# A change to a kernel

A Trainium2 kernel in raw Bass. Each change is traced through the code before it is run; then its result is given, and at the end why.

## The inputs

From the reference program:

~~~python
kernel_name = 'mk_xattn_seq_d2_seqx_r4_a7b5fe'
~~~

The reference program's inputs, by name, type and shape:

~~~text
x: float32 [16, 128, 512]
ctx_2048: float32 [16, 128, 512]
mask_1x1xSxS2_fc1: float32 [1, 1, 128, 128]
mask_Bx1xSxS2_ff1: float32 [16, 1, 128, 128]
mask_BxS2_bf1: bool [16, 128]
L0_xattn_ln1_s: float32 [512]
L0_xattn_ln1_b: float32 [512]
L0_xattn_w_qkv: float32 [512, 1536]
L0_xattn_b_qkv: float32 [1536]
L0_xattn_w_ao: float32 [512, 512]
L0_xattn_b_ao: float32 [512]
L0_xattn_ln2_s: float32 [512]
L0_xattn_ln2_b: float32 [512]
L0_xattn_w_q: float32 [512, 512]
L0_xattn_b_q: float32 [512]
L0_xattn_w_kv: float32 [512, 1024]
L0_xattn_b_kv: float32 [1024]
L0_xattn_w_co: float32 [512, 512]
L0_xattn_b_co: float32 [512]
L0_xattn_ln3_s: float32 [512]
L0_xattn_ln3_b: float32 [512]
L0_xattn_w1: float32 [512, 2048]
L0_xattn_b1: float32 [2048]
L0_xattn_w2: float32 [2048, 512]
L0_xattn_b2: float32 [512]
L1_xattn_Wq: float32 [512, 512]
L1_xattn_Wk: float32 [512, 512]
L1_xattn_Wv: float32 [512, 512]
L1_xattn_Wo: float32 [512, 512]
L1_xattn_ln_gamma: float32 [512]
L1_xattn_ln_beta: float32 [512]
L1_xattn_gate: float32 [1]
~~~

## The kernel

This version passes the check below. Parts that the changes do not touch are left out, as marked.

~~~python
from collections import namedtuple
from contextlib import ExitStack
import concourse.bass as bass
from concourse import mybir
NB, T, H = 16, 128, 512
NH, HD = 16, 32
KC = H // 128
GB = 2
GT = GB * T
NG = NB // GB
FF = 4 * H
NPAIR = FF // 256
# ... lines 13 to 17 left out
A, B, D = 0, 1, 2
# ... lines 19 to 31 left out
Step = namedtuple("Step", "phase b prev ends units fill weight ahead")
# ... lines 33 to 38 left out
def attention_steps(phase):
    steps = []
    for b in range(NB):
        odd, q = b % 2, b // 2
        fill, units = None, [None] * 3
# ... lines 44 to 59 left out
        if b < 12 or (phase == A and b < 14):
            units = [(phase, q + 1, 3 * odd + i) for i in range(3)]
        elif phase == A:
            units = [(B, 0, 3 * odd + i) for i in range(3)]
        elif b < 14:
            units = [(phase, 7, (0, 4)[odd]), (phase, 7, (1, 5)[odd]), None]
        elif phase == B:
            units = [None, (phase, 7, (2, 3)[odd]), None]
        else:
            units = [(phase, 7, (2, 3)[odd]), None, None]
        weight = None if phase == D or (phase == B and b >= 14) else (b // 4 + (4, 8)[phase], b % 4)
        steps.append(Step(phase, b, b > 0 or phase == B, b > 1 or phase == B, units, fill, weight, None))
    return steps
STEPS = [attention_steps(p) for p in (A, B, D)]
for _p in (A, B, D):
    _next = STEPS[_p][1:] + (STEPS[B][:1] if _p == A else [])
    STEPS[_p] = [s._replace(ahead=n.fill) for s, n in zip(STEPS[_p], _next)] + STEPS[_p][len(_next):]
FILLS = ([ln_fill(0, 0, 0), ln_fill(0, 1, 1)] + [s.fill for p in (A, B) for s in STEPS[p] if s.fill]
         + [mlp_fill(q) for q in range(1, NG)] + [ln_fill(3, 0, 1), raw_fill(D, 0, 0), ln_fill(3, 1, 1)]
         + [s.fill for s in STEPS[D] if s.fill])
BEFORE = dict(zip(FILLS[1:], FILLS))
STEP_FILLS = ({s.fill for p in (A, B, D) for s in STEPS[p] if s.fill} | {ln_fill(3, 1, 1)}) - {FILLS[2]}
CHUNKS = [(u, c) for u in (2, 0, 1, 3) for c in range(KC)]
CHUNKS += [_s.weight for _s in STEPS[A] + STEPS[B] if _s.weight]
# ... lines 84 to 101 left out
for _s in STEPS[A] + STEPS[B]:
# ... lines 103 to 113 left out
for _p in (A, B, D):
    if _p == D:
        _ORDER += [(D, 0, n) for n in range(6)]
    _ORDER += [u for s in STEPS[_p] for u in s.units if u]
HALF_COUNT = {u: n + 1 for n, u in enumerate(_ORDER)}
PLACE = {u: n for p in (A, B, D) for s in STEPS[p] for n, u in enumerate(s.units) if u}
# ... lines 120 to 130 left out
def build(nc, x, enc, mask_a, mask_b, mask_d, weights, columns, rows, gate, ident_in, out):
# ... lines 132 to 134 left out
    with ExitStack() as ctx:
# ... lines 136 to 168 left out
        ps = ctx.enter_context(nc.psum_tensor("psum", [128, 8, 512], f32))
        S_BANK, F_BANK, T_BANK, U_BANK = 0, 2, 4, 6
        spread = nc.dram_tensor("row_sums_spread", (4, KC * T), f32, kind="Internal").ap()
        xs = [x] + [nc.dram_tensor(f"stream{n}", (NB * T, H), f32, kind="Internal").ap() for n in (1, 2, 3)] + [out]
# ... lines 173 to 200 left out
        s_rc = sem("row_sums_out")
# ... lines 202 to 209 left out
        s_th = sem("tanh")
        s_wlod = sem("w_lo_by_dve")
        s_stat = sem("ln_statistics")
        s_xhat = sem("normalised")
        s_fhi = sem("fill_hi")
        s_rlo = sem("raw_fill_lo")
        s_mba = sem("mask_bias_of_a")
        s_mb = sem("mask_bias_made")
        s_mb2 = sem("mask_bias_inf")
        s_masked = sem("masked")
        s_max = sem("row_max")
        s_rt = sem("row_sum_inverse")
        s_rq = sem("last_row_sum_inverse")
        s_scaled = sem("last_rows_scaled")
        s_cx = sem("ctx_normalised")
        s_ptd = sem("probT_by_dve")
        s_clo = sem("ctx_lo")
        s_v = sem("v_out")
        s_x = sem("stream_updated")
        s_in = sem("tanh_argument")
        s_gy = sem("gelu_twice")
        s_ghi = sem("gelu_hi")
        s_glo = sem("gelu_lo")
        s_power = sem("minus_half_set")
        s_rstd0 = sem("ln_rstd_of_first_tile")
        s_wlo = sem("w_lo")
        s_rstd = sem("ln_rstd")
        s_flo = sem("fill_lo")
        s_biased = sem("biased")
        s_resb = sem("residual_plus_bias")
        heads = lambda v: v.rearrange("p (h n) -> p h n", n=T)
        hidden_x, hidden_w = (v[:, :, :, :].rearrange("p g c n -> p (g c n)") for v in (qT, kT))
        hx = lambda n: hidden_x[:, 512 * (n % 4):512 * (n % 4) + 512]
        hw = lambda n: hidden_w[:, 512 * (n % 4):512 * (n % 4) + 512]
        slot_of = lambda unit: unit % SLOTS
# ... lines 245 to 251 stand in the diff
            return F_BANK if fill in STEP_FILLS else T_BANK
        def source(fill):
            if fill.ln is None:
                return enc if fill.phase == B else xs[3]
            return (x, xs[1], xs[2], enc)[fill.ln]
        def bias_row(name):
            return rows[ROW[name]:ROW[name] + 1, :].to_broadcast([128, H])
        def sp_program():
            def load_tiles(fill):
                was = BEFORE.get(fill)
                for t in range(GB):
                    if was:
                        if was.ln is None:
                            sp.wait_ge(s_fr, 2 * was.n + t + 1)
                        else:
                            sp.wait_ge(s_flo, 2 * was.n + t + 1)
                    dst = lnx[:, t, :]
                    src = source(fill)[bass.ds(fill.q * GT + t * T, T), :]
                    sp.dma_start(dst, src).then_inc((s_rawx if fill.ln is None else s_lnx)[t], 16)
            def load_chunk(chunk):
                buf, n = STAGE_OF[chunk]
                if n > 1:
                    was = STAGED[buf][n - 2]
                    if was in LO_COUNT_DVE:
                        sp.wait_ge(s_wlod, LO_COUNT_DVE[was])
                    else:
                        sp.wait_ge(s_wlo, LO_COUNT[was])
                sp.dma_start(raw[:, buf, :], weights[chunk[0], chunk[1], :, :]).then_inc(s_raw[buf], 16)
            def load_residual(slot, n, stream, row):
                if n > 0:
                    sp.wait_ge(s_store[slot], 16 * n)
                sp.dma_start(res[:, slot, :], xs[stream][bass.ds(row * T, T), :]).then_inc(s_res[slot], 16)
            def store_residual(slot, count, stream, row):
                sp.wait_ge(s_x, count)
                sp.dma_start(xs[stream][bass.ds(row * T, T), :], res[:, slot, :]).then_inc(s_store[slot], 16)
# ... lines 287 to 310 left out
            def step(st):
                g = item(st)
                if st.ends and g not in (2, 34):
                    store_stream(g - 3)
                if st.ends:
# ... lines 316 to 322 left out
                if st.prev:
# ... lines 324 to 347 left out
            for st in STEPS[A]:
# ... lines 349 to 353 left out
            for st in STEPS[B]:
# ... lines 355 to 394 left out
            load_tiles(STEPS[D][0].fill)
            for st in STEPS[D]:
# ... lines 397 to 404 left out
        def pe_program():
            def half_out(phase, q, n):
                name, half = HALVES[phase][n]
                if name != "v":
                    pe.wait_ge(s_qk, qk_count(phase, q, n))
                elif phase == D:
                    pe.wait_ge(s_va, 2 * q + half + 1)
                else:
                    pe.wait_ge(s_v, 16 * phase + 2 * q + half + 1)
            def project(phase, q, n, bank, parts=(0, 1)):
                name, half = HALVES[phase][n]
                unit = UNITS[phase][name]
                slot = slot_of(unit)
                buf = q % 2 if phase == A else int((name == "q") == (phase == B))
                if 0 in parts:
                    last = half if name == "v" else 1
                    if phase == A:
                        pe.wait_ge(s_flo, 2 * ln_fill(0, q, 0).n + last + 1)
                    elif phase == B and name != "q":
                        pe.wait_ge(s_rlo, 2 * raw_fill(B, q, 0).n + last + 1)
                    elif phase == B:
                        pe.wait_ge(s_flo, 2 * ln_fill(1, q, 0).n + last + 1)
                    elif name != "q":
                        pe.wait_ge(s_flo, 2 * ln_fill(3, q, 0).n + last + 1)
                    else:
                        pe.wait_ge(s_rlo, 2 * raw_fill(D, q, 0).n + last + 1)
                    if q == 0:
                        if (unit, KC - 1) in LO_COUNT_DVE:
                            pe.wait_ge(s_wlod, LO_COUNT_DVE[unit, KC - 1])
                        else:
                            pe.wait_ge(s_wlo, LO_COUNT[unit, KC - 1])
                        if unit == 1:
                            pe.wait_ge(s_wlod, LO_COUNT_DVE[1, 1])
                for part in parts:
                    if name == "v":
                        tok = slice(T * half, T * half + T)
                        for c in range(2 * part, 2 * part + 2):
                            for i, (a, w) in enumerate(((xhi, whi), (xhi, wlo), (xlo, whi))):
                                mm = pe.matmul(ps[:, bank, :], a[:, buf, c, tok], w[:, slot, c, :],
                                               start=c == 0 and i == 0, stop=c == KC - 1 and i == 2)
                    else:
                        o = slice(128 * (2 * half + part), 128 * (2 * half + part) + 128)
                        for c in range(KC):
                            for i, (w, a) in enumerate(((whi, xhi), (whi, xlo), (wlo, xhi))):
                                mm = pe.matmul(ps[:, bank, GT * part:GT * part + GT], w[:, slot, c, o], a[:, buf, c, :],
                                               start=c == 0 and i == 0, stop=c == KC - 1 and i == 2)
                if 1 in parts:
                    mm.then_inc(s_half, 1)
            def scores(g, before):
# ... lines 454 to 456 left out
                    pe.wait_ge(s_masked, 2 * g)
                if before:
                    fill_out(before)
                if g == 32:
                    pe.wait_ge(s_x, 48)
                tk = slice(T * half, T * half + T)
                for c in range(KC):
                    for j in range(4):
                        r = slice(32 * j, 32 * j + 32)
                        mm = pe.matmul(ps[:, S_BANK + j, T * c:T * c + T], qT[r, gp, c, tk], kT[r, gp, c, tk],
                                       start=True, stop=True)
                mm.then_inc(s_scores, 1)
            def fill_out(fill):
                if fill.ln is None:
                    pe.wait_ge(s_rlo, 2 * fill.n + 2)
                else:
                    pe.wait_ge(s_y, fill.n + 1)
            def transpose_prob(g, c, before):
                bank = T_BANK + c % 2
                if g == 47:
                    pe.wait_ge(s_scaled, c + 1)
                else:
                    pe.wait_ge(s_exp, 4 * g + c + 1)
                if c >= 2:
                    if c % 2 == 0:
                        pe.wait_ge(s_pta, 2 * g + 1)
                    else:
                        pe.wait_ge(s_ptd, 2 * g + 1)
                elif before:
                    fill_out(before)
                else:
                    pe.wait_ge(s_cx, 2 * (g - 1) + c + 1)
                for j in range(4):
# ... lines 490 to 503 stand in the diff
            def times_v(g):
                phase, q, gp, half = g // 16, (g % 16) // 2, (g // 2) % 2, g % 2
                pe.wait_ge(s_pta, 2 * g + 2)
                pe.wait_ge(s_ptd, 2 * g + 2)
                if phase == D:
                    pe.wait_ge(s_va, 2 * q + half + 1)
                else:
                    pe.wait_ge(s_v, 16 * phase + 2 * q + half + 1)
                for c in range(KC):
                    for j in range(4):
                        h = 4 * c + j
                        mm = pe.matmul(ps[32 * j:32 * j + 32, T_BANK + c // 2, T * c:T * c + T], vv[:, gp, half, h * HD:h * HD + HD],
                                       prob[:, g % 2, T * h:T * h + T], start=True, stop=True)
                    mm.then_inc(s_pv, 1)
            def fill_transpose(fill, before):
                if fill == ln_fill(3, 1, 1):
                    pe.wait_ge(s_x, 32 + 2 * (NG - 1))
                elif fill in STEP_FILLS:
                    pe.wait_ge(s_masked, 2 * before + 2)
                elif isinstance(before, Fill):
                    fill_out(before)
                elif before is not None:
                    pe.wait_ge(s_cx, 2 * before + 2)
                for t in range(GB):
                    if fill.ln is None:
                        pe.wait_ge(s_rawx[t], 16 * (fill.n + 1))
                    else:
                        pe.wait_ge(s_xhat, 2 * fill.n + t + 1)
                    for c in range(KC):
                        mm = pe.transpose(ps[:, fill_bank(fill) + t, 128 * c:128 * c + 128], lnx[:, t, 128 * c:128 * c + 128], ident[:, :])
                    mm.then_inc(s_fr if fill.ln is None else s_ft, 1)
            def project_out(g):
                slot = slot_of(UNITS[g // 16]["o"])
# ... lines 537 to 547 left out
            def w1(p, halves=(0, 1)):
                g, jp = divmod(p, NPAIR)
                unit, bank, gp = W1_UNIT[jp // 2], U_BANK + hidden_bank(p), (g + 1) % 2
# ... lines 551 to 564 left out
                    mm.then_inc(s_h, 1)
            def w2(p):
                g, j = divmod(p, NPAIR)
                unit, gb = W2_UNIT[j // 2], gelu_buffer(p)
                slot = slot_of(unit)
                pe.wait_ge(s_glo, p + 1)
                if g == 0 and j % 2 == 0:
                    pe.wait_ge(s_wlo, LO_COUNT[unit, KC - 1])
                for t in range(GB):
                    acc = 2 * (1 - g % 2) + t
                    if j == 0:
                        if g == 0:
                            pe.wait_ge(s_masked, 64)
                        elif g > 1:
                            pe.wait_ge(s_x, 32 + 2 * (g - 2) + t + 1)
                    n = 0
                    for e in range(2):
                        tok = slice(GT * e + T * t, GT * e + T * t + T)
                        for a, w in ((chi, whi), (chi, wlo), (clo, whi)):
                            mm = pe.matmul(ps[:, acc, :], a[:, gb, tok], w[:, slot, 2 * (j % 2) + e, :],
                                           start=j == 0 and n == 0, stop=j == NPAIR - 1 and n == 5)
                            n += 1
                mm.then_inc(s_w2, 1)
            def w1_bank_free(p):
                if p == 0:
                    half_out(B, 7, 4)
                elif p < 5:
                    pe.wait_ge(s_hx, p)
                elif p == 5:
                    pe.wait_ge(s_x, 32)
                else:
                    pe.wait_ge(s_hx, p - 1)
            def step(i, st):
                phase, b = st.phase, st.b
# ... lines 599 to 604 stand in the diff
                    scores(g, ln_fill(3, 1, 1))
                else:
                    scores(g, was.fill if was and was.fill in STEP_FILLS else None)
# ... lines 608 to 614 stand in the diff
                if st.prev:
                    row_sums(g - 1)
                    transpose_prob(g - 1, 0, {1: FILLS[2], 33: raw_fill(D, 0, 0)}.get(g))
# ... lines 618 to 625 stand in the diff
                    transpose_prob(g - 1, 2, None)
# ... lines 627 to 633 stand in the diff
                    half_out(*st.units[1])
                    project_out(g - 2)
            def last_steps_of_b():
                for b in (14, 15):
# ... lines 638 to 643 stand in the diff
                    transpose_prob(g - 1, 0, None)
                    transpose_prob(g - 1, 1, None)
                    row_sums_out(g - 1)
                    project(*unit, U_BANK + 1)
                    transpose_prob(g - 1, 2, None)
                    transpose_prob(g - 1, 3, None)
                    w1_bank_free(2 * b - 27)
                    w1(2 * b - 27)
                    half_out(*unit)
                    project_out(g - 2)
                times_v(30)
                w2(0)
                row_sums(31)
                transpose_prob(31, 0, None)
                transpose_prob(31, 1, None)
                row_sums_out(31)
                project_out(30)
                transpose_prob(31, 2, None)
                transpose_prob(31, 3, None)
                w1_bank_free(4)
                w1(4)
                times_v(31)
                w2(1)
                project_out(31)
# ... lines 668 to 678 stand in the diff
                row_sums_out(45)
                project_out(44)
                times_v(45)
                scores(47, None)
                half_out(D, 7, 2)
                project(D, 7, 3, U_BANK)
                row_sums(46)
                transpose_prob(46, 0, None)
                transpose_prob(46, 1, None)
                row_sums_out(46)
                project_out(45)
                transpose_prob(46, 2, None)
                transpose_prob(46, 3, None)
                times_v(46)
                transpose_prob(47, 0, None)
                transpose_prob(47, 1, None)
                half_out(D, 7, 3)
                project_out(46)
                transpose_prob(47, 2, None)
                transpose_prob(47, 3, None)
                times_v(47)
                project_out(47)
            def warm_up(times):
                for k in range(times):
                    pe.transpose(ps[:, U_BANK + 1, 128 * (k % 4):128 * (k % 4) + 128], ident[:, :], ident[:, :])
            def first_values():
                def product(t, a, w, c, first, last):
                    return pe.matmul(ps[:, U_BANK + t, :], a[:, 0, c, T * t:T * t + T], w[:, 2, c, :], start=first, stop=last)
                for t in range(GB):
                    pe.wait_ge(s_fhi, t + 1)
                    for c in range(KC):
                        if t == 0:
                            pe.wait_ge(s_whi, HI_COUNT[2, c])
                        product(t, xhi, whi, c, c == 0, False)
# ... lines 713 to 730 left out
            half_out(A, 0, 4)
            project(A, 0, 0, U_BANK)
            half_out(A, 0, 5)
            project(A, 0, 1, U_BANK + 1)
            fill_transpose(FILLS[1], FILLS[0])
            half_out(A, 0, 0)
            project(A, 0, 2, U_BANK)
            half_out(A, 0, 1)
            project(A, 0, 3, U_BANK + 1)
            for phase in (A, B):
                for i, st in enumerate(STEPS[phase]):
                    if phase == A and i == 0:
                        half_out(A, 0, 2)
                        half_out(A, 0, 3)
# ... lines 745 to 764 left out
            project(D, 0, 0, U_BANK)
            w2(NG * NPAIR - 1)
            pe.wait_ge(s_hx, NG * NPAIR)
            project(D, 0, 1, U_BANK + 1)
            fill_transpose(ln_fill(3, 1, 1), None)
            for n in range(2, 6):
                half_out(D, 0, n - 2)
                project(D, 0, n, U_BANK + n % 2)
            half_out(D, 0, 4)
            half_out(D, 0, 5)
            for i, st in enumerate(STEPS[D]):
# ... lines 776 to 778 left out
        def act_program():
# ... lines 780 to 800 left out
            def qk_out(phase, q, n):
                name, half = HALVES[phase][n]
                gp, bank = q % 2, U_BANK + unit_bank(phase, q, n)
# ... lines 804 to 818 left out
            def v_out(q, n):
                half = HALVES[D][n][1]
                bank = U_BANK + unit_bank(D, q, n)
                turn = 16 + q
                act.wait_ge(s_half, half_count(D, q, n))
                act.wait_ge(s_pv, 4 * (2 * (turn - 2) + half + 1))
                act.activation(vv[:, q % 2, half, :], ps[:, bank, :], ACT.Copy).then_inc(s_va, 1)
            def half_out(phase, q, n):
                if HALVES[phase][n][0] != "v":
                    qk_out(phase, q, n)
                elif phase == D:
                    v_out(q, n)
# ... lines 831 to 844 left out
            def row_sums_out(g):
                act.wait_ge(s_r, g + 1)
                if g:
                    act.wait_ge(s_rst, 16 * g)
                act.activation(rsumT[:, :], ps[0:NH, row_sum_bank(g), 0:T], ACT.Copy).then_inc(s_rc, 1)
# ... lines 850 to 877 left out
                for t in range(GB):
                    src = ps[:, fill_bank(fill) + t, :].rearrange("p (c n) -> p c n", c=KC)
                    act.wait_ge(s_fr, 2 * fill.n + t + 1)
                    if t == 0:
                        inputs_free(fill)
                    act.activation(xhi[:, fill.buf, :, T * t:T * t + T], src, ACT.Copy).then_inc(s_rhi, 1)
            def fill_out(fill):
                if fill.ln is None:
                    fill_hi(fill)
                else:
                    fill_scale(fill)
            def tanh(p):
                act.wait_ge(s_in, p + 1)
                act.activation(hw(p), hw(p), ACT.Tanh, scale=GELU_A * GELU_C).then_inc(s_th, 1)
            def hidden_out(p):
                jp, bank = p % NPAIR, U_BANK + hidden_bank(p)
                act.wait_ge(s_h, p + 1)
                if p == 0:
                    act.wait_ge(s_scores, 30)
                elif p == 2:
                    act.wait_ge(s_scores, 32)
                elif p >= 4:
                    act.wait_ge(s_gy, p - 3)
                for e in range(2):
                    col = COL["b1"] + 2 * jp + e
                    ins = act.activation(hx(p)[:, GT * e:GT * e + GT], ps[:, bank, GT * e:GT * e + GT], ACT.Identity,
                                         bias=cols[:, col:col + 1])
                ins.then_inc(s_hx, 1)
                act.wait_ge(s_hx, p + 1)
                if p >= 4:
                    act.wait_ge(s_glo, p - 3)
                act.activation(hw(p), hx(p), ACT.Square).then_inc(s_sq, 1)
            def step(st):
                g = item(st)
# ... lines 912 to 934 stand in the diff
                if g == 1:
                    split(STEPS[A][0].weight)
                if st.weight and g:
                    split(st.weight)
            def last_steps_of_b():
                for b in (14, 15):
                    g = 16 + b
                    context_hi(g - 2, 0)
                    context_hi(g - 2, 1)
                    for chunk in LATE[b][:3]:
                        split(chunk)
                    row_sums_out(g - 1)
                    prob_out(g - 1, 0)
                    hidden_out(2 * b - 28)
                    exps(g, 0)
                    prob_out(g - 1, 2)
                    exps(g, 1)
                    hidden_out(2 * b - 27)
                    exps(g, 2)
                    exps(g, 3)
                    split(LATE[b][3])
                    tanh(b - 14)
                context_hi(30, 0)
                context_hi(30, 1)
                for chunk in LATE[NB][:2]:
                    split(chunk)
                row_sums_out(31)
                prob_out(31, 0)
                tanh(2)
                split(LATE[NB][2])
                prob_out(31, 2)
                split(LATE[NB][3])
                hidden_out(4)
                context_hi(31, 0)
                context_hi(31, 1)
            def last_steps_of_d():
                context_hi(44, 0)
                context_hi(44, 1)
                row_sums_out(45)
# ... lines 974 to 977 left out
                half_out(D, 7, 2)
# ... lines 979 to 982 left out
                row_sums_out(46)
                prob_out(46, 0)
                exps(47, 0)
                half_out(D, 7, 3)
# ... lines 987 to 991 left out
                exps(47, 3)
                prob_out(47, 0)
                prob_out(47, 2)
                context_hi(47, 0)
                context_hi(47, 1)
            act.wait_ge(s_power, 1)
            act.activation(gatec[:, 1:2], power[:, 0:1], ACT.Tanh).then_inc(s_table, 1)
            act.wait_ge(s_first, 32)
            for c in range(KC):
                split((2, c))
            act.wait_ge(s_ft, 2)
            for c in range(KC):
                cs = slice(128 * c, 128 * c + 128)
                ins = act.activation(lnx[:, 1, cs], ps[:, T_BANK + 1, cs], ACT.Identity,
                                     bias=cols[:, COL["ln1_b"] + c:COL["ln1_b"] + c + 1],
                                     scale=cols[:, COL["ln1_s"] + c:COL["ln1_s"] + c + 1])
            ins.then_inc(s_y, 1)
            for u in (0, 1):
                whole = prob[:, u, :].rearrange("p (c n) -> p c n", c=KC)
                act.wait_ge(s_start[u], 16)
                for c in range(KC):
                    act.activation(whi[:, u, c, :], whole[:, c, :], ACT.Copy).then_inc(s_whi, 1)
            half_out(A, 0, 0)
            half_out(A, 0, 1)
            fill_scale(FILLS[1])
            half_out(A, 0, 2)
            half_out(A, 0, 3)
            for c in range(KC):
                split((3, c))
            act.wait_ge(s_const, 48)
            act.wait_ge(s_table, 1)
            act.activation(gatec[:, 1:2], gatec[:, 0:1], ACT.Tanh).then_inc(s_tanh, 1)
            for phase in (A, B):
                for st in STEPS[phase]:
# ... lines 1026 to 1034 stand in the diff
                hidden_out(p)
                if jp == (5 if g == 0 else 4):
                    fill_scale(mlp_fill(g + 1) if g < NG - 1 else ln_fill(3, 0, 1))
                if (g, jp) == (0, 6):
                    for c in range(KC):
                        split((15, c))
                if g == NG - 1 and jp in LAST_SPLITS:
                    unit, c = LAST_SPLITS[jp]
                    split((unit, c))
                    split((unit, c + 1))
            fill_hi(raw_fill(D, 0, 0))
            tanh(NG * NPAIR - 1)
            half_out(D, 0, 0)
            half_out(D, 0, 1)
            fill_scale(ln_fill(3, 1, 1))
            for n in range(2, 6):
                half_out(D, 0, n)
            for c in range(KC):
                split((19, c))
            for st in STEPS[D]:
                if st.b < 14:
                    step(st)
            last_steps_of_d()
        def dve_program():
            def split(chunk):
                unit, c = chunk
                slot = slot_of(unit)
                buf, n = STAGE_OF[chunk]
                dve.wait_ge(s_whi, HI_COUNT[chunk])
                dve.tensor_tensor(wlo[:, slot, c, :], raw[:, buf, :], whi[:, slot, c, :].bitcast(f32),
                                  ALU.subtract).then_inc(s_wlod, 1)
            def statistics(fill):
                n = fill.n
                for t in range(GB):
# ... lines 1069 to 1146 left out
            def inverse_sums(g):
                par = g % 2
                dve.wait_ge(s_exp, 4 * g + 4)
                if g >= 2:
                    dve.wait_ge(s_r, g - 1)
                dve.reciprocal(rtotal[:, par, :].rearrange("p (j c) -> p c j", c=KC),
                               total[:, par, :].rearrange("p (c j) -> p c j", j=4)).then_inc(s_rt, 1)
# ... lines 1154 to 1166 left out
            def v_out(phase, q, n):
                name, half = HALVES[phase][n]
                if name != "v" or phase == D:
                    return
                bank = U_BANK + unit_bank(phase, q, n)
                turn = 8 * phase + q
                dve.wait_ge(s_half, half_count(phase, q, n))
                if turn >= 2:
                    dve.wait_ge(s_pv, 4 * (2 * (turn - 2) + half + 1))
                if phase == B and q == 0:
                    dve.wait_ge(s_row, 16)
                dve.tensor_tensor(vv[:, q % 2, half, :], ps[:, bank, :], brow[:, ROW_SLOT["AB"[phase] + "_v"], :],
                                  ALU.add).then_inc(s_v, 1)
            def stream(g):
                par = g % 2
                dve.wait_ge(s_o, g + 1)
                if g // 16 == D:
                    dve.wait_ge(s_res[par], 16 * (g // 2 + 1 + 8))
                    dve.scalar_tensor_tensor(res[:, par, :], ps[:, out_bank(g), :], gatec[:, 1:2], res[:, par, :],
                                             ALU.mult, ALU.add).then_inc(s_x, 1)
                else:
                    dve.wait_ge(s_resb, g + 1)
                    dve.tensor_tensor(res[:, par, :], ps[:, U_BANK + 1, :], res[:, par, :], ALU.add).then_inc(s_x, 1)
            def gelu_hi(p):
                dve.wait_ge(s_th, p + 1)
                dve.scalar_tensor_tensor(hw(p), hw(p), 1.0, hx(p), ALU.add, ALU.mult).then_inc(s_gy, 1)
                dve.wait_ge(s_gy, p + 1)
                if p == 3:
                    dve.wait_ge(s_o, 32)
                elif p in (1, 2):
                    dve.wait_ge(s_w2, p)
                elif p:
                    dve.wait_ge(s_w2, p - 1)
                dve.tensor_scalar(chi[:, gelu_buffer(p), :], hw(p), 0.5, None, ALU.mult).then_inc(s_ghi, 1)
            def gelu_lo(p):
                dve.wait_ge(s_ghi, p + 1)
                dve.scalar_tensor_tensor(clo[:, gelu_buffer(p), :], hw(p), 0.5, chi[:, gelu_buffer(p), :].bitcast(f32),
                                         ALU.mult, ALU.subtract).then_inc(s_glo, 1)
            def tanh_argument(p):
                dve.wait_ge(s_sq, p + 1)
                dve.scalar_tensor_tensor(hw(p), hw(p), 1.0 / GELU_A, hx(p), ALU.add, ALU.mult).then_inc(s_in, 1)
            def mlp_out(g):
                for t in range(GB):
                    dve.wait_ge(s_w2, NPAIR * (g + 1))
                    dve.wait_ge(s_resb, 32 + 2 * g + t + 1)
                    dve.tensor_tensor(res[:, t, :], ps[:, 2 * (1 - g % 2) + t, :], res[:, t, :], ALU.add).then_inc(s_x, 1)
            def scale_rows(g, quarter):
                par = g % 2
                hs = slice(4 * quarter, 4 * quarter + 4)
                P = heads(prob[:, par, 512 * quarter:512 * quarter + 512])
                dve.wait_ge(s_exp, 4 * g + quarter + 1)
                if quarter == 0:
                    dve.wait_ge(s_r, g - 1)
                dve.reciprocal(rtotal[:, par, hs], total[:, par, hs]).then_inc(s_rq, 1)
                dve.wait_ge(s_rq, quarter + 1)
                dve.tensor_tensor(P, P, rtotal[:, par, hs].unsqueeze(2).to_broadcast([128, 4, T]), ALU.mult).then_inc(s_scaled, 1)
            def step(st):
                phase, b, g = st.phase, st.b, item(st)
                if st.ends:
                    context(g - 2, 0)
# ... lines 1227 to 1234 stand in the diff
                    context_lo(g - 2, 1)
                if st.prev:
                    prob_out(g - 1, 1)
                v_out(*st.units[0])
                row_max(g, 0)
                if st.fill and st.fill.ln is None:
                    fill_split(st.fill)
                row_max(g, 1)
                if st.fill and st.fill.ln is not None:
                    fill_split(st.fill)
# ... lines 1245 to 1255 stand in the diff
                for b in (14, 15):
                    g = 16 + b
                    context(g - 2, 0)
                    context(g - 2, 1)
                    make_mask_bias(g)
                    mask_scores(g, 0)
                    mask_scores(g, 1)
                    inverse_sums(g - 1)
                    context_lo(g - 2, 0)
                    context_lo(g - 2, 1)
                    prob_out(g - 1, 1)
                    row_max(g, 0)
                    row_max(g, 1)
                    prob_out(g - 1, 3)
                    v_out(B, 7, b - 12)
                    if b == 15:
                        gelu_hi(0)
                        gelu_lo(0)
                    tanh_argument(b - 14)
                    stream(g - 2)
                context(30, 0)
                context(30, 1)
                inverse_sums(31)
                context_lo(30, 0)
                context_lo(30, 1)
                prob_out(31, 1)
                tanh_argument(2)
                gelu_hi(1)
                gelu_lo(1)
                stream(30)
                prob_out(31, 3)
                tanh_argument(3)
                context(31, 0)
                context(31, 1)
                context_lo(31, 0)
# ... lines 1291 to 1298 stand in the diff
                make_mask_bias(46)
                mask_scores(46, 0)
                row_max(46, 0)
                mask_scores(46, 1)
                row_max(46, 1)
                inverse_sums(45)
                context_lo(44, 0)
                context_lo(44, 1)
                prob_out(45, 1)
                prob_out(45, 3)
                make_mask_bias(47)
                stream(44)
                context(45, 0)
                context(45, 1)
                mask_scores(47, 0)
                row_max(47, 0)
                mask_scores(47, 1)
                row_max(47, 1)
                inverse_sums(46)
                context_lo(45, 0)
                context_lo(45, 1)
                prob_out(46, 1)
                scale_rows(47, 0)
                stream(45)
                prob_out(46, 3)
                scale_rows(47, 1)
                context(46, 0)
                context(46, 1)
                context_lo(46, 0)
                context_lo(46, 1)
                prob_out(47, 1)
                scale_rows(47, 2)
                scale_rows(47, 3)
                stream(46)
# ... lines 1333 to 1335 left out
                stream(47)
# ... lines 1337 to 1359 left out
            first_hi(0)
            for c in range(KC):
                if c == 2:
                    dve.wait_ge(s_y, 1)
                    first_hi(1)
                dve.wait_ge(s_raw[c], 16)
                dve.wait_ge(s_whi, HI_COUNT[2, c])
                dve.tensor_tensor(wlo[:, 2, c, :], raw[:, c, :], whi[:, 2, c, :].bitcast(f32), ALU.subtract).then_inc(s_wlod, 1)
            whole = prob[:, 0, :].rearrange("p (c n) -> p c n", c=KC)
            for c in range(KC):
                dve.wait_ge(s_whi, HI_COUNT[0, c])
                dve.wait_ge(s_start[0], 16)
                dve.tensor_tensor(wlo[:, 0, c, :], whole[:, c, :], whi[:, 0, c, :].bitcast(f32), ALU.subtract).then_inc(s_wlod, 1)
            dve.wait_ge(s_avrow, 16)
            v_out(A, 0, 4)
            v_out(A, 0, 5)
            statistics(FILLS[1])
            normalise(FILLS[1])
            whole = prob[:, 1, :].rearrange("p (c n) -> p c n", c=KC)
            dve.wait_ge(s_start[1], 16)
            for c in range(2):
                dve.wait_ge(s_whi, HI_COUNT[1, c])
                dve.tensor_tensor(wlo[:, 1, c, :], whole[:, c, :], whi[:, 1, c, :].bitcast(f32), ALU.subtract).then_inc(s_wlod, 1)
            dve.wait_ge(s_const, 48)
            dve.tensor_scalar(mbias[:, 0, :], msk[:, 0, :], 1.0, 10000.0, ALU.subtract, ALU.mult).then_inc(s_mba, 1)
            fill_split(FILLS[1])
            statistics(FILLS[2])
            normalise(FILLS[2])
            dve.wait_ge(s_tanh, 1)
            dve.wait_ge(s_wlo, LO_COUNT[1, KC - 1])
            for phase in (A, B):
                for st in STEPS[phase]:
                    if phase == A or st.b < 14:
                        step(st)
# ... lines 1394 to 1401 stand in the diff
                if jp == (6 if g == 0 else 5):
                    gelu_lo(p - 1)
                    tanh_argument(p)
                else:
                    tanh_argument(p)
                    gelu_lo(p - 1)
                fill = mlp_fill(g + 1) if g < NG - 1 else ln_fill(3, 0, 1)
                if jp == 1:
                    mlp_out(g - 1)
                if jp == 2:
                    statistics(fill)
                if jp == 3:
                    normalise(fill)
                if jp == (5 if g == 0 else 4):
                    fill_split(fill)
                if g == NG - 1 and jp in LAST_SPLITS:
                    unit, c = LAST_SPLITS[jp]
                    split((unit, c))
                    split((unit, c + 1))
            gelu_hi(NG * NPAIR - 1)
            gelu_lo(NG * NPAIR - 1)
            fill_split(raw_fill(D, 0, 0))
            statistics(ln_fill(3, 1, 1))
            mlp_out(NG - 1)
            normalise(ln_fill(3, 1, 1))
            fill_split(ln_fill(3, 1, 1))
            for st in STEPS[D]:
                if st.b < 14:
                    step(st)
            last_steps_of_d()
        def pool_program():
            def split(chunk):
                unit, c = chunk
                slot = slot_of(unit)
# ... lines 1436 to 1470 left out
            def step(st):
# ... lines 1472 to 1477 left out
                if st.ends and phase != D:
# ... lines 1479 to 1483 left out
                if g == 1:
                    split(STEPS[A][0].weight)
# ... lines 1486 to 1521 left out
            for phase in (A, B):
                for st in STEPS[phase]:
# ... lines 1524 to 1547 left out
            for st in STEPS[D]:
# ... lines 1549 to 1584 left out
~~~

## The check

Each version is built for the chip and then run in the instruction-level simulator with its race detector on. The run must end, and the outputs must be finite and agree with the reference within bounds. A version can fail by a data race, a semaphore race, a deadlock, NaN or inf, wrong values, a read of memory that it has not written, or a refusal by the build. The simulator fills memory that was never written with NaN and refuses most reads of bytes that still belong to an earlier tile.

## Change 1, to the kernel above

~~~diff
--- before.py
+++ after.py
@@ -245,7 +245,9 @@
         def item(st):
             return 16 * st.phase + st.b
         def row_sum_bank(g):
-            return U_BANK if g in (0, 32) else U_BANK + 1
+            return U_BANK if sums_late(g) else U_BANK + 1
+        def sums_late(g):
+            return g in (0, 28, 32, 44)
         def out_bank(g):
             return U_BANK if g == 47 else U_BANK + 1
         def fill_bank(fill):
@@ -490,14 +492,16 @@
                     s = T * (4 * c + j)
                     mm = pe.transpose(ps[:, bank, T * j:T * j + T], prob[:, g % 2, s:s + T], ident[:, :])
                 mm.then_inc(s_tr, 1)
+            def stream_out(g):
+                pe.wait_ge(s_x, g + 1 if g < 32 else g + 17)
             def row_sums(g):
                 pe.wait_ge(s_rt, g + 1)
-                if g in (0, 32):
-                    half_out(g // 16, 1, 3)
+                if sums_late(g):
+                    half_out(*STEPS[g // 16][g % 16 + 1].units[0])
                 elif g in (1, 33):
                     half_out(g // 16, 1, 4)
                 else:
-                    pe.wait_ge(s_x, g - 1 if g < 32 else g + 15)
+                    stream_out(g - 2)
                 pe.transpose(ps[0:NH, row_sum_bank(g), 0:T], rtotal[:, g % 2, :], ident[:, :]).then_inc(s_r, 1)
             def row_sums_out(g):
                 pe.wait_ge(s_rc, g + 1)
@@ -599,6 +603,7 @@
                 g = item(st)
                 steps = STEPS[phase]
                 was = steps[i - 1] if i else (STEPS[A][-1] if phase == B else None)
+                late = sums_late(g - 1)
                 if st.ends:
                     times_v(g - 2)
                 if g == 32:
@@ -608,7 +613,9 @@
                 if was and (was.units[2] or was.units[0]):
                     half_out(*(was.units[2] or was.units[0]))
                 project(*st.units[0], U_BANK)
-                if st.prev and not st.ends:
+                if late:
+                    if st.ends:
+                        stream_out(g - 3)
                     project(*st.units[1], U_BANK + 1)
                 if g == 0:
                     fill_transpose(st.fill, FILLS[1])
@@ -618,8 +625,8 @@
                     transpose_prob(g - 1, 1, {1: FILLS[2], 33: raw_fill(D, 0, 0)}.get(g))
                 if st.fill and g:
                     fill_transpose(st.fill, g)
-                if st.ends or not st.prev:
-                    if st.ends:
+                if not late:
+                    if st.prev:
                         row_sums_out(g - 1)
                     project(*st.units[1], U_BANK + 1)
                 if st.prev:
@@ -627,7 +634,7 @@
                     transpose_prob(g - 1, 3, None)
                 if st.units[2]:
                     half_out(*st.units[0])
-                    if st.prev and not st.ends:
+                    if late:
                         row_sums_out(g - 1)
                     project(*st.units[2], U_BANK)
                 if st.ends:
@@ -638,6 +645,8 @@
                     g, unit = 16 + b, (B, 7, b - 12)
                     times_v(g - 2)
                     scores(g, mlp_fill(0) if b == 14 else None)
+                    if b == 14:
+                        row_sums_out(28)
                     w1_bank_free(2 * b - 28)
                     w1(2 * b - 28)
                     row_sums(g - 1)
@@ -668,11 +677,11 @@
             def last_steps_of_d():
                 times_v(44)
                 scores(46, None)
+                row_sums_out(44)
+                project(D, 7, 2, U_BANK)
                 row_sums(45)
                 transpose_prob(45, 0, None)
                 transpose_prob(45, 1, None)
-                half_out(D, 7, 4)
-                project(D, 7, 2, U_BANK)
                 transpose_prob(45, 2, None)
                 transpose_prob(45, 3, None)
                 half_out(D, 7, 5)
@@ -912,23 +921,29 @@
                 if st.ends:
                     context_hi(g - 2, 0)
                     context_hi(g - 2, 1)
+                late = sums_late(g - 1)
+                if st.prev and not late:
+                    row_sums_out(g - 1)
                 half_out(*st.units[0])
-                if st.prev and not st.ends:
+                if late and not st.ends:
                     half_out(*st.units[1])
+                if late:
+                    row_sums_out(g - 1)
                 if st.prev:
-                    row_sums_out(g - 1)
                     prob_out(g - 1, 0)
                 if st.fill:
                     fill_out(st.fill)
-                if not st.prev:
+                if not st.prev or not st.units[2]:
                     half_out(*st.units[1])
                 exps(g, 0)
-                if st.ends:
+                if not st.prev:
+                    half_out(*st.units[2])
+                if st.ends and st.units[2]:
                     half_out(*st.units[1])
                 if st.prev:
                     prob_out(g - 1, 2)
                 exps(g, 1)
-                if st.units[2]:
+                if st.prev and st.units[2]:
                     half_out(*st.units[2])
                 exps(g, 2)
                 exps(g, 3)
@@ -1026,9 +1041,9 @@
                     if phase == A or st.b < 14:
                         step(st)
             last_steps_of_b()
+            tanh(3)
             split((13, 2))
             split((13, 3))
-            tanh(3)
             for p in range(5, NG * NPAIR):
                 g, jp = divmod(p, NPAIR)
                 tanh(p - 1)
@@ -1227,8 +1242,10 @@
                     context(g - 2, 1)
                 make_mask_bias(g)
                 mask_scores(g, 0)
+                if st.ends:
+                    inverse_sums(g - 1)
                 mask_scores(g, 1)
-                if st.prev:
+                if st.prev and not st.ends:
                     inverse_sums(g - 1)
                 if st.ends:
                     context_lo(g - 2, 0)
@@ -1245,11 +1262,11 @@
                 if st.prev:
                     prob_out(g - 1, 3)
                 v_out(*st.units[1])
+                if st.units[2]:
+                    v_out(*st.units[2])
                 if st.ahead and st.ahead.ln is not None:
                     statistics(st.ahead)
                     normalise(st.ahead)
-                if st.units[2]:
-                    v_out(*st.units[2])
                 if st.ends:
                     stream(g - 2)
             def last_steps_of_b():
@@ -1291,8 +1308,10 @@
                 context_lo(31, 1)
                 gelu_hi(2)
                 gelu_lo(2)
+                stream(31)
+                gelu_hi(3)
+                gelu_lo(3)
                 tanh_argument(4)
-                stream(31)
             def last_steps_of_d():
                 context(44, 0)
                 context(44, 1)
@@ -1394,8 +1413,6 @@
             last_steps_of_b()
             statistics(mlp_fill(1))
             normalise(mlp_fill(1))
-            gelu_hi(3)
-            gelu_lo(3)
             for p in range(5, NG * NPAIR):
                 g, jp = divmod(p, NPAIR)
                 gelu_hi(p - 1)
~~~

### Trace

1. The diff, in order.
- `row_sum_bank` / `sums_late`: the row sums of 28 and 44 move from PSUM bank 7 (`U_BANK + 1`) to bank 6 (`U_BANK`), joining 0 and 32.
- PE `stream_out` and `row_sums`: the waits on `s_x` are factored out. Late sums wait for unit 0 of the next step.
- PE `step`: `late` replaces `st.prev and not st.ends`. `project` of unit 1 and `row_sums_out` move for late steps.
- PE `last_steps_of_b`: `row_sums_out(28)` comes before `w1(0)`.
- PE `last_steps_of_d`: `project(D, 7, 2, U_BANK)` moves ahead of `row_sums(45)`, and `half_out(D, 7, 4)` goes.
- ACT `step`: `row_sums_out` comes first when not late, and units 1 and 2 move around `exps`.
- ACT: `tanh(3)` moves before two splits of unit 13.
- DVE `step`: `inverse_sums` moves between the two masks, and `v_out` of unit 2 comes before `statistics`.
- DVE end of B: `stream(31)`, `gelu_hi(3)` and `gelu_lo(3)` now precede `tanh_argument(4)`.

2. Which PE steps change? `late` holds for g = 1, 29, 33, 45. The old `prev and not ends` held for 1 and 33 only, because phase B always has `ends`. At g = 0 and 32, `late` is false and `prev` is false, so unit 1 is projected without a row-sum wait, as before. At g = 16, `sums_late(15)` is false, so `row_sums_out(15)` still precedes unit 1. Only 29 and 45 take a new PE path.

3. PE at g = 29. Units are (B,7,4), (B,7,5), None.
- `half_out(B,7,0)` is waited through `was.units[0]`, then bank 6 takes (B,7,4). Bank 6 held nothing later than (B,7,0), since the sums of 27 are in bank 7.
- Bank 7 last took `project_out(26)`. `stream_out(26)` waits `s_x >= 27`, which is `stream(26)`, the reader. Then (B,7,5) goes in.
- `row_sums(28)` waits `s_rt >= 29`, then `half_out(*STEPS[1][13].units[0])`, that is (B,7,4). Bank 6 is then read out before the transpose overwrites it.
- `project_out(27)` follows `half_out(B,7,5)`, so bank 7 is free too.

4. Can that wait in `row_sums(28)` deadlock? If (B,7,4) were a v half, its reader would be DVE `v_out(*st.units[0])`. That is queued after `prob_out(28, 1)`, which needs a transpose queued on PE behind `row_sums(28)`. That would be a cycle. `HALVES` is left out, but `last_steps_of_b` shows DVE calling `v_out(B, 7, b - 12)` for n = 2, 3, while the printed ACT code there calls no `half_out`. PE waits `half_out(*unit)` for both, so halves 2 and 3 are v in phase B, and 4 and 5 are q or k halves drained by ACT. ACT at 29 runs `half_out(units[0])` before `row_sums_out(28)` and `prob_out(28, 0)`. The chain is PE project, ACT drain, PE row sums, ACT row sums: no cycle.

5. When is bank 6 reused after the sums of 28? `units[2]` is None, so step 29 has no `row_sums_out`. The next writer is `w1(0)`, preceded by the new `row_sums_out(28)`, `s_rc >= 29`. ACT posts that in its step 29 with no need of `w1`. `row_sums(29)` goes to bank 7 after `stream_out(27)`, `s_x >= 28`, covering `project_out(27)`. Closed.

6. PE at g = 45. Here `s_x` is 32 after A and B plus 16 from the MLP, so `stream(g)` posts g + 17. `stream_out(42)` waits 59 and frees bank 7 for (D,7,5). `row_sums(44)` waits (D,7,4), drained by ACT whatever its name, since phase D v halves go through ACT `v_out`; its possible `s_pv` wait reaches at most 4·44 = 176, posted by `times_v(43)` earlier in PE's step 45.
In the tail, `row_sums_out(44)` waits `s_rc >= 45` before (D,7,2) overwrites bank 6. The removed `half_out(D, 7, 4)` was already met in `row_sums(44)`. `row_sums(45)` waits `s_x >= 60`, which is `stream(43)`, queued at the end of DVE step 45. `HALF_COUNT` order 4, 5, 2, 3 matches the issue order.

7. Is each ACT call made exactly once?
- g = 0, 32: unit 1 by `not st.prev`, unit 2 after `exps(g, 0)`.
- g = 1, 33: unit 1 by `late and not st.ends`; both later unit-1 conditions are false.
- ends with three units: unit 1 after `exps(g, 0)`, unit 2 after `exps(g, 1)`.
- g = 28, 29, 44, 45: unit 1 by `not st.units[2]`; the `ends and units[2]` branch is skipped.
Row sums run once, early if not late and after unit 0 if late. The relative order of units is kept, so the increment counts of `s_qk` keep their meaning.

8. Does ACT's early `row_sums_out(g-1)` block anything that PE needs first? At g = 28 it waits `s_r >= 28`. PE reaches `row_sums(27)` after `times_v(26)`, `scores(28)` and (B,7,0), needing `s_rt >= 28` and `s_x >= 26`. DVE posts the former after `mask_scores(28, 0)`, with exponentials from ACT's step 27. The DVE `context(26, ·)` calls before it pair with ACT `context_hi` calls queued ahead of the row sums. PE does not need unit 0 drained until after the transposes. At g = 28 and 44, ACT's earlier unit 1 needs only PE work that is independent of `exps(g, ·)`; `fill_transpose` waits masks, not exponentials.

9. DVE `inverse_sums(g-1)` between masks waits `s_exp >= 4(g-1)+4` and `s_r >= g-2`, both from the previous step or before. The latter protects `rtotal` of the same parity. It does not need the second mask. `v_out` of unit 2 waits for PE's third project, which needs `half_out(units[0])` and transposes already served by `prob_out(g-1, 1)` and `(g-1, 3)`. The moved statistics feed only the next step's `fill_transpose`, so no earlier PE instruction waits on them.

10. End of B. ACT's `tanh(3)` waits `s_in >= 4` from `tanh_argument(3)`, which DVE issues before `context(31, 0)`; ACT has already passed `context_hi(31, 1)`. On DVE, `gelu_hi(3)` waits `s_th >= 4` and `s_o >= 32`. PE's `project_out(31)` depends on `context_lo(31, 1)`, queued earlier, and `w2(1)` is before it. `tanh_argument(4)` waits `s_sq >= 5`, from `hidden_out(4)`, which needs only `s_h >= 5`, `s_gy >= 1` and `s_glo >= 1`. Its slot 0 differs from slot 3 of gelu 3. The removed late `gelu_hi(3)` pair is not duplicated, and the loop resumes with `gelu_hi(4)`.

11. PSUM between engines: the Trainium skill's PSUM page says two engines on one bank and quadrant at once collide and asks for semaphore guards by bank. Every moved write to banks 6 and 7 has such a guard: steps 3, 5 and 6. The transposes and matmuls there open no accumulation group across each other, because each project closes before the row-sum transpose starts.

12. Weighing: the riskiest new access is the row-sum transpose of 28 into bank 6, both as an overwrite of (B,7,4) and as a possible cycle. It is closed by `half_out(*STEPS[g // 16][g % 16 + 1].units[0])` draining through ACT, and by `row_sums_out(28)` before `w1(0)`. The omitted bodies of `qk_out`, `exps` and the SP step are unchanged and leave a small doubt. The forecast is a pass.

Verdict before the run: it passes the check (chance of passing: 90 in 100).

### Result

The version passed the check. It also gave the right result on a Trainium2 chip.

## Why change 1 passed

A near version failed with a data race:

~~~text
PsumBankConflict: PSUM bank conflict (core 0): DVE READ(psum) and the earlier PE WRITE(psum) both use PSUM bank 7, partitions 0-31, and nothing orders them: the earlier instruction is PE instruction #3826 and engine DVE is only synchronized with PE instructions through #3762.
Prior Instruction I-5763 :  PE Matmult out=[dt.float32@psum_set+3584:[[4096, 128], [1, 256]]] in=[dt.float32r@inputs_lo_set+1536:[[2048, 128], [1, 256]], dt.float32r@weights_hi_set+9472:[[16384, 128], [1, 128]]] start_tensor_calc=False stop_tensor_calc=False tile_size=(128, 128) tile_position=(0, 0) 
[cut]
~~~

From that version to this one:

~~~diff
--- before.py
+++ after.py
@@ -493,4 +493,6 @@
                     mm = pe.transpose(ps[:, bank, T * j:T * j + T], prob[:, g % 2, s:s + T], ident[:, :])
                 mm.then_inc(s_tr, 1)
+            def stream_out(g):
+                pe.wait_ge(s_x, g + 1 if g < 32 else g + 17)
             def row_sums(g):
                 pe.wait_ge(s_rt, g + 1)
@@ -500,5 +502,5 @@
                     half_out(g // 16, 1, 4)
                 else:
-                    pe.wait_ge(s_x, g - 1 if g < 32 else g + 15)
+                    stream_out(g - 2)
                 pe.transpose(ps[0:NH, row_sum_bank(g), 0:T], rtotal[:, g % 2, :], ident[:, :]).then_inc(s_r, 1)
             def row_sums_out(g):
@@ -613,4 +615,6 @@
                 project(*st.units[0], U_BANK)
                 if late:
+                    if st.ends:
+                        stream_out(g - 3)
                     project(*st.units[1], U_BANK + 1)
                 if g == 0:
~~~

The easiest place to break is bank 7 in the late steps g = 29 and 45. There unit 1 is now projected into `U_BANK + 1` before `row_sums(g - 1)`. Before the change, g = 29 ran `row_sums(28)` first, and its `s_x >= 27` wait meant DVE's `stream(26)` had finished reading `project_out(26)` from bank 7. The late branch of `row_sums` now waits for unit 0 instead. `stream_out(g - 3)` puts the drain wait back ahead of the projection: `s_x >= 27` at g = 29 and `s_x >= 59` at g = 45.

The near version lacks that call. Its message names a PE matmul writing at `psum_set+3584`, which is 7 · 512, so bank 7. It uses weights as one operand and 256 tokens as the other, the form of a q or k half. The DVE read is synchronized with PE only through #3762. The read is likely `stream(26)`, which waits on `s_o`, and the write is likely the (B,7,5) projection; the message does not name the DVE instruction.

The deciding rule comes from the Trainium skill's PSUM page: guard by semaphore any two engines on one bank and quadrant. The message applies it. The new bank 6 use is kept right by `half_out(*STEPS[g // 16][g % 16 + 1].units[0])` and the `row_sums_out` calls.

The trace in hindsight. The forecast was right. Step 3 decided it: it named `project_out(26)` as the last writer of bank 7 and `stream_out(26)`, `s_x >= 27`, as the wait that frees it; step 6 gave 59 for g = 45. Step 12 ranked bank 6 as riskiest, while the near run failed on bank 7, which step 3 had closed. Step 4 inferred the left-out `HALVES` from printed calls, and step 5 took the bank of `w1(0)` from the left-out `hidden_bank`. The pass settles the deadlock doubt and the doubt over the omitted bodies of `qk_out` and `exps`; the chip run gave the right result.

To carry over. When a matmul into a shared PSUM bank is moved ahead of an instruction whose wait also freed that bank, name the bank's last reader and check that a wait before the moved write still covers it.
